# Finishing the last row group on the vector engine: quotient, residual, bn_stats layer norm and its hand-offs to the pool and store queues

A Trainium2 kernel in raw Bass, reviewed for correctness before it was run.

## The reference

~~~python
import numpy as np
import jax
import jax.numpy as jnp
def _softmax(x, axis=-1):
    return jax.nn.softmax(x, axis=axis)
def _gelu(x):
    return jax.nn.gelu(x, approximate=True)
def _silu(x):
    return jax.nn.silu(x)
def _sigmoid(x):
    return jax.nn.sigmoid(x)
def _layernorm(x, axis=-1, eps=1e-5):
    m = jnp.mean(x, axis=axis, keepdims=True)
    v = jnp.var(x, axis=axis, keepdims=True)
    return (x - m) / jnp.sqrt(v + eps)
def _scatter_add(tgt, idx, src, axis=0):
    return tgt.at[idx].add(src)
def _segment_sum(src, seg, n):
    return jax.ops.segment_sum(src, seg, n)
kernel_name = 'mk_adj_resnorm_d1_adj_256_247aac'
def setup_inputs(seed: int = 0):
    np.random.seed(seed)
    _w = jnp.asarray
    def _rec_inputs():
        import jax
        import jax.numpy as jnp
        _gk = jax.random.key(seed)
        x = -0.0005207 + 1.001 * jax.random.normal(jax.random.fold_in(_gk, 1), (8192, 256), jnp.float32)
        _w = (1.0 + jnp.arange(8192, dtype=jnp.float32)) ** -0.5
        _w = _w / _w.mean()
        _pij = jnp.clip(0.00390625 * _w[:, None] * _w[None, :], 0.0, 1.0)
        _a = jax.random.uniform(jax.random.fold_in(_gk, 2), (8192, 8192)) < _pij
        _af = _a.astype(jnp.float32)
        adj = _af
        return x, adj
    x, adj = _rec_inputs()
    def _L0_gnn_setup():
        import jax, jax.numpy as jnp
        import numpy as np
        N = 8192
        IN_DIM = 512
        HID = 256
        REL_DIM = 256
        key = jax.random.key(seed)
        ks = jax.random.split(key, 8)
        s = 1.0 / np.sqrt(IN_DIM)
        return {'relation': jax.random.normal(ks[0], (N, REL_DIM), dtype=jnp.float32), 'context': jax.random.normal(ks[1], (N, IN_DIM), dtype=jnp.float32), 'adj_tensor': jax.random.randint(ks[2], (N, N), 0, 2).astype(jnp.float32), 'W_common': jax.random.normal(ks[3], (HID, IN_DIM), dtype=jnp.float32) * s, 'w_left': jax.random.normal(ks[4], (HID,), dtype=jnp.float32) * (1.0 / np.sqrt(HID)), 'b_left': jax.random.normal(ks[5], (), dtype=jnp.float32) * 0.01, 'w_right': jax.random.normal(ks[6], (HID,), dtype=jnp.float32) * (1.0 / np.sqrt(HID)), 'b_right': jax.random.normal(ks[7], (), dtype=jnp.float32) * 0.01}
    _L0_gnn_all = _L0_gnn_setup()
    _L0_gnn_in = {k: v for k, v in _L0_gnn_all.items() if k in ('context', 'W_common', 'w_left', 'b_left', 'w_right', 'b_right', )}
    del _L0_gnn_all
    return {
        "x": x,
        "adj": adj,
        "L0_gnn_context": _L0_gnn_in["context"],
        "L0_gnn_W_common": _L0_gnn_in["W_common"],
        "L0_gnn_w_left": _L0_gnn_in["w_left"],
        "L0_gnn_b_left": _L0_gnn_in["b_left"],
        "L0_gnn_w_right": _L0_gnn_in["w_right"],
        "L0_gnn_b_right": _L0_gnn_in["b_right"],
    }
def reference(x, adj, L0_gnn_context, L0_gnn_W_common, L0_gnn_w_left, L0_gnn_b_left, L0_gnn_w_right, L0_gnn_b_right):
    import jax
    import jax.numpy as jnp
    def _L0_gnn_ref(relation, context, adj_tensor, W_common, w_left, b_left, w_right, b_right):
        import jax, jax.numpy as jnp
        import numpy as np
        N = 8192
        IN_DIM = 512
        HID = 256
        REL_DIM = 256
        in_fts = context @ W_common.T
        left = in_fts @ w_left + b_left
        right = in_fts @ w_right + b_right
        logits = left[:, None] + right[None, :]
        logits = jnp.where(logits >= 0, logits, 0.2 * logits)
        logits = jnp.where(adj_tensor <= 0.0, -jnp.inf, logits)
        coefs = jax.nn.softmax(logits, axis=-1)
        x = coefs @ relation
        return jax.nn.relu(x)
    x = _layernorm(x + _L0_gnn_ref(x, L0_gnn_context, adj, L0_gnn_W_common, L0_gnn_w_left, L0_gnn_b_left, L0_gnn_w_right, L0_gnn_b_right), axis=-1)
    return x
_drawn_inputs = setup_inputs
def setup_inputs(seed=0):
    import zlib
    import numpy as np
    out = dict(_drawn_inputs(seed))
    spreads = {}
    factors = {}
    for name, (base, spread) in spreads.items():
        noise = np.random.default_rng([zlib.crc32(name.encode()), seed]).standard_normal(out[name].shape)
        drawn = base * np.exp(spread * noise) if base else spread * noise
        out[name] = jnp.asarray(drawn.astype(out[name].dtype))
    for name, factor in factors.items():
        out[name] = (out[name] * factor).astype(out[name].dtype)
    return out
~~~

## The kernel before

This version passed the check below.

~~~python
import math
import concourse.bass as bass
from concourse import mybir
from contextlib import ExitStack
F32 = mybir.dt.float32
F16 = mybir.dt.float16
I32 = mybir.dt.int32
ALU = mybir.AluOpType
ACT = mybir.ActivationFunctionType
AX = mybir.AxisListType
def build(nc, x, adj, ctx_in, w_common, w_left, b_left, w_right, b_right, out):
    N, D = x.shape
    CIN = ctx_in.shape[1]
    HID = w_common.shape[0]
    P = 128
    Q = 4
    B = P // Q
    NQ = N // Q
    JB = NQ // B
    NS = N // B
    SG = P // B
    NG = N // P
    XL = D + 8
    XW = XL
    NB = 4
    NY = 4
    CT = 8
    NCH = JB // CT
    XCH = [(0, 16), (16, 32), (32, 48), (48, 56), (56, 64)]
    NX = len(XCH)
    SW = 8
    LB = 4
    NLB = NG // LB
    LW = LB * SG
    NPL = 12
    NHI = 2
    HB = JB // 2
    WSCALE = 2.0 ** 10
    FSCALE = 2.0 ** 14
    PSCALE = 2.0 ** 15
    KEEP = 2.0 ** 126
    BIG = 2.0 ** 100
    SPREAD = 10.0
    SLOPE = 0.2
    EPS = 1e-5
    FLOOR = -1e28
    GEN = 19
    stack = ExitStack()
    with stack:
        def sb(name, shape, dt=F32):
            return stack.enter_context(nc.sbuf_tensor(name, shape, dt))
        def sem(name):
            return stack.enter_context(nc.semaphore(name))
        X = sb("X", [P, JB, XW])
        T = sb("T", [P, 2, JB, P])
        xs2 = sb("xs2", [P, HB, D])
        strip = sb("strip", [P, NB, NQ])
        gw = sb("gw", [P, NQ])
        arow = sb("arow", [P, NS])
        ident = sb("ident", [P, P])
        ones = sb("ones", [B, P])
        R = sb("R", [P, Q, B])
        r = sb("r", [P, JB])
        E = sb("E", [P, JB + LW])
        Et = sb("Et", [P, JB + LW])
        word = sb("word", [P, JB + LW])
        L = sb("L", [P, LB, SG])
        F = sb("F", [P, JB])
        Fx = sb("Fx", [P, JB])
        SS = sb("SS", [P, JB // SW])
        rT = sb("rT", [P, JB])
        wcol = sb("wcol", [P, 2, HID // P])
        bias = sb("bias", [P, 2])
        small = sb("small", [P, 80])
        y = xs2[:, 0:NY, :]
        xrow = xs2[:, NY:NY + 2, :]
        junk_row = xs2[:, NY + 2, :]
        lctx01 = gw[:, :].rearrange("p (g k) -> p g k", k=CIN)
        lctx = xs2[:, 8:16, :].rearrange("p j d -> p (j d)").rearrange("p (g k) -> p g k", k=CIN)
        ljunk = xs2[:, 16:20, :].rearrange("p j d -> p (j d)").rearrange("p (b k) -> p b k", k=CIN)
        Xflat = X[:, :, :].rearrange("p j w -> p (j w)")
        X16 = Xflat.bitcast(F16).rearrange("p (j w) -> p j w", w=2 * XW)
        T16 = T[:, :, :, :].rearrange("p b j m -> p (b j m)").bitcast(F16).rearrange(
            "p (b j m e) -> p b j m e", b=2, j=JB, e=2)
        word16 = word[:, :].bitcast(F16).rearrange("p (j e) -> p j e", e=2)
        Thalf = [T[:, o, :, :].rearrange("p j m -> p (j m)") for o in range(2)]
        CW = CT * CIN
        ctx_home = [Thalf[1][:, 0:CW], Thalf[1][:, CW:2 * CW], Thalf[0][:, 0:CW], Thalf[0][:, CW:2 * CW]]
        ctx_home += [Xflat[:, c * CW:(c + 1) * CW] for c in range(4)]
        cstage = [home.rearrange("p (t k) -> p t k", k=CIN) for home in ctx_home]
        xs1 = Thalf[1].rearrange("p (j d) -> p j d", d=D)
        W = strip[:, 3, 0:2 * CIN].rearrange("p (h k) -> p h k", h=2)
        wrep = strip[:, 3, 2 * CIN:2 * CIN + 4 * P].rearrange("p (c h m) -> p c h m", c=2, h=2)
        def xrows(j, n=1):
            half = xs2 if j < HB else xs1
            rows = half[:, j % HB:j % HB + n, :]
            return rows if n > 1 else rows.rearrange("p j d -> p (j d)")
        order = list(range(JB - 1, -1, -1))
        when = {j: i for i, j in enumerate(order)}
        cut = [0, 44, JB - NPL, JB]
        mx2, ssx = small[:, 0:2], small[:, 2:3]
        amx = small[:, 4:7]
        cap, flag, zero, warm = (small[:, c:c + 1] for c in range(8, 12))
        pe2, sc = small[:, 14:15], small[:, 15:16]
        half = small[:, 16:17].bitcast(I32)
        power = small[:, 17:18]
        mnq, m1, mn, nmax, c4 = small[:, 18:19], small[:, 19:20], small[:, 20:21], small[:, 21:22], small[:, 22:26]
        nb1, nb2 = small[:, 26:27], small[:, 27:28]
        mxc, diag = small[0:3, 28:29], small[0:3, 29:32]
        c1, c2, bsum = small[:, 64:65], small[:, 65:66], small[:, 74:75]
        l4, S4 = small[:, 66:70], small[:, 70:74]
        lw = slice(JB, JB + LW)
        def st(c, o):
            return small[:, 32 + 8 * o + c:33 + 8 * o + c]
        psum2 = stack.enter_context(nc.psum_tensor("ps", [P, 2, 512], F32))
        ps = [psum2[:, i, :] for i in range(2)]
        pt = stack.enter_context(nc.psum_tensor("pt", [P, 512], F32))
        vl = stack.enter_context(nc.psum_tensor("vl", [P, CIN], F32))
        tab = stack.enter_context(nc.psum_tensor("tab", [P, NQ], F32))
        gw16 = gw[:, :].bitcast(F16)
        s_id = sem("identity_ready")
        s_one = sem("ones_ready")
        s_w = sem("weights_in")
        s_wc = sem("weight_vectors_in")
        s_b = sem("biases_in")
        s_ctx = [sem(f"context_in{s}") for s in range(NCH)]
        s_lc = sem("group_context_in")
        s_const = sem("selectors_ready")
        s_ld = sem("left_dots_done")
        s_lm = sem("left_by_strip_ready")
        s_lb = sem("left_on_all_quadrants")
        s_la = sem("left_read")
        s_lx = sem("left_exponent_ready")
        s_le = sem("left_exponentials_ready")
        s_lw = sem("left_word_steps")
        s_x = [sem(f"x_in{c}") for c in range(NX)]
        s_wrep = sem("w_replicated")
        s_v = sem("v_ready")
        s_dot = sem("dots_done")
        s_lr = sem("right_ready")
        s_stat = sem("r_extremes_by_partition")
        s_bc = sem("maxima_transposed")
        s_dg = sem("maxima_on_diagonal")
        s_all = sem("maxima_on_all_partitions")
        s_amx = sem("maxima_copied")
        s_set = sem("vector_setup_steps")
        s_arg = sem("exponents_ready")
        s_exp = sem("exponentials_ready")
        s_word = sem("word_steps")
        s_gt = sem("general_table_steps")
        s_tab = sem("tables_ready")
        s_ss = sem("x_square_sums")
        s_sc = sem("x_scale_steps")
        s_Fx = sem("x_factors_ready")
        s_xh = sem("x_high_ready")
        s_xl = sem("x_low_ready")
        s_xf = sem("x_scaled_in_place")
        s_xp = sem("x_low_ready_by_pool")
        s_one_col = sem("ones_column_steps")
        s_adj = [sem(f"adj_in{b}") for b in range(NB)]
        s_m = sem("mask_or_exponentials_ready")
        s_p = sem("words_masked")
        s_t = sem("words_transposed")
        s_mm = sem("products_done")
        s_z = sem("general_exponents_ready")
        s_gen = sem("general_steps")
        s_pack = sem("general_pack_steps")
        s_wrel = sem("general_first_exponential")
        s_xr = [sem(f"xrow_in{o}") for o in range(2)]
        s_rd = sem("reciprocal_ready")
        s_y = sem("quotient_ready")
        s_res = sem("residual_ready")
        s_nm = sem("mean_ready")
        s_var = sem("variance_ready")
        s_ve = sem("variance_eps_ready")
        s_rstd = sem("rstd_ready")
        s_nmr = sem("shift_ready")
        s_out = sem("rows_normalised")
        s_store = [sem(f"rows_stored{o}") for o in range(NY)]
        block = stack.enter_context(nc.Block())
        def strip_quarter(queue, n, q):
            queue.dma_start(strip[q * B:(q + 1) * B, n % NB, :], adj[n * B:(n + 1) * B, q * NQ:(q + 1) * NQ],
                            max_dma_last_dim=NQ).then_inc(s_adj[n % NB], 16)
        def x_quarter(queue, c, q):
            j0, j1 = XCH[c]
            queue.dma_start(xrows(j0, j1 - j0)[q * B:(q + 1) * B, :, :].rearrange("p (a b) d -> p a (b d)", b=2),
                            x[q * NQ + j0 * B:q * NQ + j1 * B, :].rearrange("(a p b) d -> p a (b d)", p=B, b=2)).then_inc(s_x[c], 16)
        @block.sync
        def _(sp):
            def load_strip(n):
                for q in (0, 2, 1, 3):
                    strip_quarter(sp, n, q)
            def store(g):
                sp.wait_ge(s_out, g + 1)
                sp.dma_start(out[g * P:(g + 1) * P, :], y[:, g % NY, :]).then_inc(s_store[g % NY], 16)
            def load_xrow(g):
                if g >= 2:
                    sp.wait_ge(s_res, g - 1)
                sp.dma_start(xrow[:, g % 2, :], x[g * P:(g + 1) * P, :]).then_inc(s_xr[g % 2], 16)
            def load_left_rows(b):
                rows = ctx_in[b * LB * P:(b + 1) * LB * P, :].rearrange("(g p) k -> p g k", p=P)
                sp.dma_start(lctx01 if b < 2 else lctx, rows).then_inc(s_lc, 16)
            def load_context(c):
                sp.dma_start(cstage[c], ctx_in.rearrange("(p j) k -> p j k", p=P)[:, c * CT:(c + 1) * CT, :]).then_inc(
                    s_ctx[c], 16)
            sp.dma_start(W, w_common.rearrange("(p h) k -> p h k", p=P)).then_inc(s_w, 16)
            for c, v in enumerate((w_right, w_left)):
                sp.dma_start(wcol[:, c, :], v.rearrange("(p h) -> p h", p=P)).then_inc(s_wc, 16)
            for c in range(2):
                load_context(c)
            load_left_rows(0)
            for c in range(2, NCH):
                load_context(c)
            for c, v in enumerate((b_right, b_left)):
                sp.dma_start(bias[:, c:c + 1], v.broadcast_to([P, 1])).then_inc(s_b, 16)
            sp.wait_ge(s_v, 2)
            for n in range(NB):
                for q in (0, 1):
                    strip_quarter(sp, n, q)
            sp.wait_ge(s_dot, 2 * CT)
            for c in range(NX):
                for q in (0, 1):
                    x_quarter(sp, c, q)
            sp.wait_ge(s_ld, LB)
            load_left_rows(1)
            for n in range(NS):
                g, k = divmod(n, SG)
                if n + NB < NS:
                    sp.wait_ge(s_t, n + 1)
                    load_strip(n + NB)
                if n == 2 * NB - 1:
                    sp.wait_ge(s_xl, JB - NPL)
                    sp.wait_ge(s_xp, NPL)
                    for h in range(2):
                        load_xrow(h)
                if n % LW == 12 and n // LW + 2 < NLB:
                    b = n // LW + 2
                    sp.wait_ge(s_ld, LB * b)
                    load_left_rows(b)
                if k == 2 and g >= 2:
                    load_xrow(g)
                if k == 2 and g >= 3:
                    store(g - 3)
            for g in range(NG - 3, NG):
                store(g)
            for o in range(NY):
                sp.wait_ge(s_store[o], 16 * (NG // NY))
        @block.gpsimd
        def _(pool):
            nc.gpsimd.memset(ident[:, :], 0.0).then_inc(s_id, 1)
            nc.gpsimd.memset(ones[:, :], 1.0).then_inc(s_one, 1)
            nc.gpsimd.memset(power, -0.5).then_inc(s_one, 1)
            nc.gpsimd.memset(zero, 0.0).then_inc(s_one, 1)
            pool.wait_ge(s_id, 1)
            nc.gpsimd.affine_select(out=ident[:, :], in_=ident[:, :], compare_op=ALU.not_equal, fill=1.0, base=0,
                                    pattern=[[-1, P]], channel_multiplier=1).then_inc(s_id, 1)
            pool.wait_ge(s_Fx, 1)
            pool.wait_ge(s_xl, JB - NPL)
            XB = 4
            for j in range(NPL - XB, -1, -XB):
                rows = xrows(j, XB)
                pool.wait_ge(s_xh, when[j] + 1)
                nc.gpsimd.tensor_tensor(rows, rows,
                                        Fx[:, j:j + XB].rearrange("p (j c) -> p j c", c=1).broadcast_to([P, XB, D]),
                                        ALU.mult).then_inc(s_xf, 1)
                pool.wait_ge(s_xf, (NPL - j) // XB)
                nc.gpsimd.tensor_tensor(X16[:, j:j + XB, XL:XL + D], rows, X16[:, j:j + XB, 0:D],
                                        ALU.subtract).then_inc(s_xp, XB)
            pool.wait_ge(s_one, 2)
            for g in range(NG):
                o = g % NY
                pool.wait_ge(s_var, g + 1)
                nc.gpsimd.tensor_scalar(st(4, o), st(3, o), 1.0 / D, EPS, ALU.mult, ALU.add).then_inc(s_ve, 1)
                pool.wait_ge(s_ve, g + 1)
                nc.gpsimd.tensor_tensor(st(5, o), st(4, o), power, ALU.pow).then_inc(s_rstd, 1)
                pool.wait_ge(s_rstd, g + 1)
                nc.gpsimd.tensor_tensor(st(6, o), st(2, o), st(5, o), ALU.mult).then_inc(s_nmr, 1)
        @block.tensor
        def _(pe):
            pe.wait_ge(s_w, 16)
            pe.wait_ge(s_wrep, 1)
            for c, v in enumerate((ps[0], vl)):
                for h in range(2):
                    m = nc.tensor.matmul(v[:, 0:CIN], wrep[:, c, h, :], W[:, h, :], start=(h == 0), stop=(h == 1))
                m.then_inc(s_v, 1)
            def spread_left(b):
                pe.wait_ge(s_lm, b + 1)
                if b >= 2:
                    pe.wait_ge(s_la, b - 1)
                nc.tensor.matmul(pt[:, 0:LW], R[:, :, :].rearrange("p q i -> p (q i)"),
                                 L[:, :, :].rearrange("p g s -> p (g s)"), start=True, stop=True).then_inc(s_lb, 1)
            pe.wait_ge(s_const, 3)
            spread_left(0)
            pe.wait_ge(s_id, 2)
            pe.wait_ge(s_one, 2)
            pe.wait_ge(s_stat, 2)
            nc.tensor.transpose(pt[0:2, P:2 * P], mx2, ident[:, :]).then_inc(s_bc, 1)
            pe.wait_ge(s_dg, 1)
            nc.tensor.matmul(pt[:, 2 * P:2 * P + 2], ones[0:2, :], diag[0:2, 0:2], start=True, stop=True).then_inc(s_all, 1)
            pe.wait_ge(s_sc, 1)
            nc.tensor.transpose(pt[0:1, P:2 * P], ssx, ident[:, :]).then_inc(s_bc, 1)
            pe.wait_ge(s_dg, 2)
            nc.tensor.matmul(pt[:, 2 * P:2 * P + 1], ones[0:1, :], mxc[0:1, :], start=True, stop=True).then_inc(s_all, 1)
            pe.wait_ge(s_one_col, 2)
            for g in range(NG):
                o = g % 2
                pe.wait_ge(s_t, (g + 1) * SG)
                if g >= 2:
                    pe.wait_ge(s_y, g - 1)
                for i, jb in enumerate(order if g == 0 else range(JB)):
                    hi, lo = T16[:, o, jb, :, 1], T16[:, o, jb, :, 0]
                    if g == 0:
                        pe.wait_ge(s_xh, i + 1)
                    nc.tensor.matmul(ps[o][:, 0:D + 1], hi, X16[:, jb, 0:D + 1], start=(i == 0), stop=False)
                    if g > 0:
                        nc.tensor.matmul(ps[o][:, 0:D + 1], hi, X16[:, jb, XL:XL + D + 1], start=False, stop=False)
                    m = nc.tensor.matmul(ps[o][:, 0:D + 1], lo, X16[:, jb, 0:D + 1], start=False,
                                         stop=(g > 0 and i == JB - 1))
                    if i == JB // 4 and g % LB == 2 and g // LB + 1 < NLB:
                        spread_left(g // LB + 1)
                if g == 0:
                    for i, jb in enumerate(order):
                        if jb < NPL:
                            pe.wait_ge(s_xp, NPL - jb)
                        else:
                            pe.wait_ge(s_xl, when[jb] + 1)
                        m = nc.tensor.matmul(ps[o][:, 0:D + 1], T16[:, o, jb, :, 1], X16[:, jb, XL:XL + D + 1],
                                             start=False, stop=(i == JB - 1))
                m.then_inc(s_mm, 1)
        @block.scalar
        def _(act):
            act.wait_ge(s_one, 3)
            nc.scalar.activation(warm, zero, ACT.Exp)
            act.wait_ge(s_ctx[NCH - 2], 16)
            act.wait_ge(s_v, 2)
            for n in range(NB):
                for q in (2, 3):
                    strip_quarter(nc.scalar, n, q)
            for c in range(1):
                for q in (2, 3):
                    x_quarter(nc.scalar, c, q)
            act.wait_ge(s_arg, 2)
            nc.scalar.activation(E[:, :], E[:, :], ACT.Exp, scale=1.0 - SLOPE).then_inc(s_exp, 1)
            act.wait_ge(s_arg, 3)
            nc.scalar.activation(F[:, :], F[:, :], ACT.Exp).then_inc(s_exp, 1)
            act.wait_ge(s_set, 2)
            general = act.value_load(flag.bitcast(I32)[0:1, 0:1])
            def rest_of_x(c):
                for q in (2, 3):
                    x_quarter(nc.scalar, c, q)
            def square_sums(c):
                act.wait_ge(s_x[c], 64)
                for j in range(XCH[c][0], XCH[c][1], SW):
                    nc.scalar.activation(Xflat[:, j * XW:j * XW + SW * D], xrows(j, SW).rearrange("p j d -> p (j d)"), ACT.Square,
                                         accum_out=SS[:, j // SW:j // SW + 1]).then_inc(s_ss, 1)
            def high_part(j):
                act.wait_ge(s_Fx, 1)
                nc.scalar.activation(X16[:, j, 0:D], xrows(j), ACT.Copy, scale=Fx[:, j:j + 1]).then_inc(s_xh, 1)
            def left_exponentials(b):
                act.wait_ge(s_lx, b)
                nc.scalar.activation(E[:, lw], E[:, lw], ACT.Exp, scale=1.0 - SLOPE).then_inc(s_le, 1)
            def quotient(g, o, turn):
                act.wait_ge(s_rd, g + 1)
                if not isinstance(turn, int) or turn > 0:
                    act.wait_ge(s_store[o], turn * 16)
                nc.scalar.activation(y[:, o, :], ps[o % 2][:, 0:D], ACT.Relu, scale=st(0, o)).then_inc(s_y, 1)
            def variance(g, o):
                act.wait_ge(s_res, g + 1)
                nc.scalar.activation(st(2, o), st(1, o), ACT.Copy, scale=-1.0 / D).then_inc(s_nm, 1)
                act.wait_ge(s_nm, g + 1)
                if not isinstance(g, int) or g >= 1:
                    act.wait_ge(s_var, g)
                nc.scalar.activation(junk_row, y[:, o, :], ACT.Square, bias=st(2, o),
                                     accum_out=st(3, o)).then_inc(s_var, 1)
            def normalise(g, o):
                act.wait_ge(s_nmr, g + 1)
                nc.scalar.activation(y[:, o, :], y[:, o, :], ACT.Identity, scale=st(5, o),
                                     bias=st(6, o)).then_inc(s_out, 1)
            def keep(n):
                s = strip[:, n % NB, :]
                act.wait_ge(s_adj[n % NB], 64 * (n // NB + 1))
                nc.scalar.activation(s, s, ACT.Relu, scale=KEEP).then_inc(s_m, 1)
            def exponentials(n, b):
                s = strip[:, b, :]
                act.wait_ge(s_z, n + 1)
                nc.scalar.activation(gw[:, :], s, ACT.Exp, bias=nb2, scale=-SLOPE * BIG).then_inc(s_wrel, 1)
                nc.scalar.activation(s, s, ACT.Exp, bias=nb1, scale=-BIG).then_inc(s_m, 1)
            def general_steps(it):
                for u in range(NY):
                    for k in range(SG):
                        late = not isinstance(it, int) or it * NY + u >= 2
                        o, turn = (u + 2) % NY, it - (1 if u < 2 else 0)
                        if late and k == 1:
                            quotient(it * NY + u - 2, o, turn)
                        if late and k == 2:
                            variance(it * NY + u - 2, o)
                        if late and k == 3:
                            normalise(it * NY + u - 2, o)
                        exponentials((it * NY + u) * SG + k, k % NB)
            with act.If(general == 0):
                rest_of_x(1)
                keep(0)
                keep(1)
                rest_of_x(2)
                keep(2)
                keep(3)
                rest_of_x(3)
                square_sums(0)
                rest_of_x(4)
                for c in range(1, NX):
                    square_sums(c)
                for n in range(NB, NS):
                    g, k = divmod(n, SG)
                    if k == 3 and g >= 2:
                        quotient(g - 2, (g - 2) % NY, (g - 2) // NY)
                    if k == 0 and g >= 3:
                        variance(g - 3, (g - 3) % NY)
                    if k == 1 and g >= 3:
                        normalise(g - 3, (g - 3) % NY)
                    if n < NB + 3:
                        for j in order[cut[n - NB]:cut[n - NB + 1]]:
                            high_part(j)
                    keep(n)
                    if n % LW == 0:
                        left_exponentials(n // LW)
                variance(NG - 3, (NG - 3) % NY)
                normalise(NG - 3, (NG - 3) % NY)
            with act.Else():
                for c in range(1, NX):
                    rest_of_x(c)
                for c in range(NX):
                    square_sums(c)
                for j in order:
                    high_part(j)
                general_steps(0)
                general_steps(1)
                with act.Fori(2, NG // NY) as it:
                    general_steps(it)
            for g in range(NG - 2, NG):
                quotient(g, g % NY, g // NY)
                variance(g, g % NY)
                normalise(g, g % NY)
        @block.vector
        def _(dve):
            dve.wait_ge(s_wc, 32)
            for c in range(2):
                for h in range(2):
                    m = nc.vector.tensor_copy(wrep[:, c, h, :], wcol[:, c, h:h + 1].broadcast_to([P, P]))
            m.then_inc(s_wrep, 1)
            dve.wait_ge(s_id, 2)
            nc.vector.tensor_reduce(R[:, 0, :], ident[:, :].rearrange("p (q i) -> p i q", q=Q), AX.X,
                                    ALU.add).then_inc(s_const, 1)
            nc.vector.tensor_reduce(S4, ident[:, :].rearrange("p (q i) -> p q i", q=Q), AX.X, ALU.add).then_inc(s_const, 1)
            dve.wait_ge(s_const, 1)
            nc.vector.tensor_copy(R[:, 1:Q, :], R[:, 0:1, :].broadcast_to([P, Q - 1, B])).then_inc(s_const, 1)
            def left_dot(b, q, rows, junk):
                nc.vector.scalar_tensor_tensor(out=junk, in0=rows[:, q, :], scalar=1.0, in1=vl[:, :], op0=ALU.mult,
                                               op1=ALU.mult, accum_out=l4[:, q:q + 1]).then_inc(s_ld, 1)
            def left_by_strip(b):
                dve.wait_ge(s_ld, b * LB + LB)
                nc.vector.tensor_tensor(L[:, :, :], l4.rearrange("p (g c) -> p g c", c=1).broadcast_to([P, LB, SG]),
                                        S4.rearrange("p (c s) -> p c s", c=1).broadcast_to([P, LB, SG]),
                                        ALU.mult).then_inc(s_lm, 1)
            dve.wait_ge(s_v, 1)
            for c in range(NCH):
                dve.wait_ge(s_ctx[c], 16)
                for t in range(CT):
                    j = c * CT + t
                    if j >= 4:
                        dve.wait_ge(s_dot, j - 3)
                    k = j % 4
                    nc.vector.scalar_tensor_tensor(out=tab[:, k * CIN:(k + 1) * CIN], in0=cstage[c][:, t, :], scalar=1.0,
                                                   in1=ps[0][:, 0:CIN], op0=ALU.mult, op1=ALU.mult,
                                                   accum_out=r[:, j:j + 1]).then_inc(s_dot, 1)
                if c == 2:
                    dve.wait_ge(s_dot, (c + 1) * CT)
                    dve.wait_ge(s_v, 2)
                    dve.wait_ge(s_lc, 16)
                    for q in range(LB):
                        left_dot(0, q, lctx01, tab[:, q * CIN:(q + 1) * CIN])
                    dve.wait_ge(s_const, 3)
                    left_by_strip(0)
            rmax, nrmin = amx[:, 0:1], amx[:, 1:2]
            dve.wait_ge(s_b, 32)
            nc.vector.tensor_tensor(bsum, bias[:, 0:1], bias[:, 1:2], ALU.add).then_inc(s_set, 1)
            dve.wait_ge(s_dot, JB)
            nc.vector.tensor_reduce(mx2[:, 0:1], r[:, :], AX.X, ALU.max).then_inc(s_stat, 1)
            nc.vector.tensor_reduce(mx2[:, 1:2], r[:, :], AX.X, ALU.min, negate=True).then_inc(s_stat, 1)
            nc.vector.transpose(rT[:, :].rearrange("p (c h) -> p h c", h=NHI),
                                r[:, :].rearrange("p (c h) -> p h c", h=NHI)).then_inc(s_lr, 1)
            dve.wait_ge(s_bc, 1)
            nc.vector.tensor_reduce(mxc[0:2, :], pt[0:2, P:2 * P], AX.X, ALU.max).then_inc(s_amx, 1)
            dve.wait_ge(s_amx, 1)
            nc.vector.tensor_scalar(diag[0:2, 0:2], ident[0:2, 0:2], mxc[0:2, :], None, ALU.mult).then_inc(s_dg, 1)
            dve.wait_ge(s_all, 1)
            nc.vector.tensor_copy(amx[:, 0:2], pt[:, 2 * P:2 * P + 2]).then_inc(s_amx, 1)
            dve.wait_ge(s_amx, 2)
            dve.wait_ge(s_set, 1)
            nc.vector.tensor_tensor(c1, bsum, nrmin, ALU.subtract).then_inc(s_amx, 1)
            nc.vector.scalar_tensor_tensor(out=cap, in0=rmax, scalar=-1.0, in1=nrmin, op0=ALU.mult,
                                           op1=ALU.subtract).then_inc(s_amx, 1)
            nc.vector.tensor_scalar(E[:, 0:JB], r[:, :], nrmin, -1.0, ALU.add, ALU.mult).then_inc(s_arg, 1)
            dve.wait_ge(s_amx, 4)
            dve.wait_ge(s_lb, 1)
            nc.vector.tensor_scalar(E[:, lw], pt[:, 0:LW], c1, 0.0, ALU.add, ALU.min).then_inc(s_amx, 1)
            dve.wait_ge(s_amx, 5)
            nc.vector.tensor_scalar(E[:, lw], E[:, lw], cap, None, ALU.max).then_inc(s_arg, 1)
            dve.wait_ge(s_lr, 1)
            nc.vector.tensor_scalar(F[:, :], rT[:, :], rmax, None, ALU.subtract).then_inc(s_arg, 1)
            nc.vector.tensor_scalar(flag.bitcast(I32), cap, -SPREAD, None, ALU.is_lt).then_inc(s_set, 1)
            nc.vector.tensor_tensor(c2, bsum, rmax, ALU.add).then_inc(s_amx, 1)
            dve.wait_ge(s_exp, 1)
            nc.vector.tensor_scalar(Et[:, :].bitcast(I32), E[:, :].bitcast(I32), -8192, None,
                                    ALU.bitwise_and).then_inc(s_word, 1)
            dve.wait_ge(s_word, 1)
            nc.vector.tensor_tensor(E[:, :], E[:, :], Et[:, :], ALU.subtract).then_inc(s_word, 1)
            nc.vector.tensor_scalar(word16[:, :, 1], Et[:, :], WSCALE, None, ALU.mult).then_inc(s_word, 1)
            dve.wait_ge(s_word, 2)
            nc.vector.tensor_scalar(word16[:, :, 0], E[:, :], WSCALE, None, ALU.mult).then_inc(s_word, 1)
            dve.wait_ge(s_word, 4)
            def table():
                nc.vector.transpose(tab[:, :].rearrange("p (c j) -> p j c", c=B),
                                    word[:, 0:JB].rearrange("p (j c) -> p j c", c=1).broadcast_to([P, JB, B])).then_inc(
                    s_tab, 1)
            table()
            nc.vector.tensor_copy(arow[:, 0:LW], word[:, lw]).then_inc(s_tab, 1)
            dve.wait_ge(s_tab, 2)
            dve.wait_ge(s_set, 2)
            dve.wait_ge(s_exp, 2)
            general = dve.value_load(flag.bitcast(I32)[0:1, 0:1])
            def second_left_dots():
                dve.wait_ge(s_lc, 32)
                for q in range(LB):
                    left_dot(1, q, lctx01, Thalf[0][:, q % 2 * CIN:(q % 2 + 1) * CIN])
                    if q < LB - 1:
                        dve.wait_ge(s_ld, LB + q)
                left_by_strip(1)
            def x_factors():
                dve.wait_ge(s_ss, JB // SW)
                nc.vector.tensor_reduce(ssx, SS[:, :], AX.X, ALU.max).then_inc(s_sc, 1)
                nc.vector.tensor_scalar(X16[:, :, D], F[:, :], FSCALE, None, ALU.mult).then_inc(s_one_col, 1)
                dve.wait_ge(s_bc, 2)
                nc.vector.tensor_reduce(mxc[0:1, :], pt[0:1, P:2 * P], AX.X, ALU.max).then_inc(s_dg, 1)
                dve.wait_ge(s_one_col, 1)
                nc.vector.scalar_tensor_tensor(out=X16[:, :, XL + D], in0=F[:, :], scalar=FSCALE, in1=X16[:, :, D],
                                               op0=ALU.mult, op1=ALU.subtract).then_inc(s_one_col, 1)
                dve.wait_ge(s_all, 2)
                nc.vector.tensor_scalar(half, pt[:, 2 * P:2 * P + 1].bitcast(I32), 24, None,
                                        ALU.logical_shift_right).then_inc(s_sc, 1)
                dve.wait_ge(s_sc, 2)
                nc.vector.tensor_scalar(pe2.bitcast(I32), half, 64, None, ALU.add).then_inc(s_sc, 1)
                nc.vector.tensor_scalar(sc.bitcast(I32), half, -1, 204, ALU.mult, ALU.add).then_inc(s_sc, 1)
                dve.wait_ge(s_sc, 3)
                nc.vector.tensor_scalar(pe2.bitcast(I32), pe2.bitcast(I32), 23, None,
                                        ALU.logical_shift_left).then_inc(s_sc, 1)
                dve.wait_ge(s_sc, 4)
                nc.vector.tensor_scalar(sc.bitcast(I32), sc.bitcast(I32), 23, None,
                                        ALU.logical_shift_left).then_inc(s_sc, 1)
                dve.wait_ge(s_sc, 6)
                nc.vector.tensor_scalar(Fx[:, :], F[:, :], sc, None, ALU.mult).then_inc(s_Fx, 1)
            def low_part(j):
                dve.wait_ge(s_xh, when[j] + 1)
                nc.vector.scalar_tensor_tensor(out=X16[:, j, XL:XL + D], in0=xrows(j), scalar=Fx[:, j:j + 1],
                                               in1=X16[:, j, 0:D], op0=ALU.mult, op1=ALU.subtract).then_inc(s_xl, 1)
            def general_tables():
                nc.vector.memset(F[:, :], 1.0).then_inc(s_gt, 1)
                nc.vector.tensor_scalar(word[:, 0:JB], r[:, :], rmax, -1.0 / BIG, ALU.subtract, ALU.mult).then_inc(s_gt, 1)
                dve.wait_ge(s_amx, 6)
                nc.vector.tensor_scalar(arow[:, 0:LW], pt[:, 0:LW], c2, None, ALU.add).then_inc(s_gt, 1)
                dve.wait_ge(s_gt, 3)
                table()
                dve.wait_ge(s_tab, 3)
            def left_step(b, k, fast=True):
                if not fast and isinstance(b, int) and b == 1 and k <= 11:
                    return
                if 7 <= k < 7 + LB:
                    q = k - 7
                    if q == 0:
                        dve.wait_ge(s_lc, (b + 1) * 16)
                    dve.wait_ge(s_ld, b * LB + q - 1)
                    left_dot(b, q, lctx01 if isinstance(b, int) and b == 1 else lctx, ljunk[:, q % 2, :])
                if k == 11:
                    left_by_strip(b)
                if k == 13:
                    dve.wait_ge(s_lb, b + 1)
                    if fast:
                        nc.vector.tensor_scalar(E[:, lw], pt[:, 0:LW], c1, 0.0, ALU.add, ALU.min).then_inc(s_la, 1)
                        dve.wait_ge(s_la, b)
                        nc.vector.tensor_scalar(E[:, lw], E[:, lw], cap, None, ALU.max).then_inc(s_lx, 1)
                    else:
                        a = arow[:, b * LW:(b + 1) * LW] if isinstance(b, int) else arow[:, bass.ds(b * LW, LW)]
                        nc.vector.tensor_scalar(a, pt[:, 0:LW], c2, None, ALU.add).then_inc(s_la, 1)
                if k == 14 and fast:
                    dve.wait_ge(s_le, b)
                    nc.vector.tensor_scalar(Et[:, lw].bitcast(I32), E[:, lw].bitcast(I32), -8192, None,
                                            ALU.bitwise_and).then_inc(s_lw, 1)
                    dve.wait_ge(s_lw, b * 4 - 3)
                    nc.vector.tensor_tensor(E[:, lw], E[:, lw], Et[:, lw], ALU.subtract).then_inc(s_lw, 1)
                    a16 = arow[:, b * LW:(b + 1) * LW].bitcast(F16).rearrange("p (j e) -> p j e", e=2)
                    nc.vector.tensor_scalar(a16[:, :, 1], Et[:, lw], WSCALE, None, ALU.mult).then_inc(s_lw, 1)
                    dve.wait_ge(s_lw, b * 4 - 2)
                    nc.vector.tensor_scalar(a16[:, :, 0], E[:, lw], WSCALE, None, ALU.mult).then_inc(s_lw, 1)
                if k == 15:
                    if fast:
                        dve.wait_ge(s_lw, b * 4)
                    else:
                        dve.wait_ge(s_la, b)
            def masked(n):
                s = strip[:, n % NB, :]
                dve.wait_ge(s_m, n + 1)
                nc.vector.scalar_tensor_tensor(out=s, in0=tab[:, :], scalar=arow[:, n:n + 1], in1=s, op0=ALU.max,
                                               op1=ALU.min).then_inc(s_p, 1)
            def general_weights(n, b, use):
                s = strip[:, b, :]
                s16 = s.bitcast(F16).rearrange("p (c e) -> p c e", e=2)
                hi = gw16[:, 0:NQ]
                an = arow[:, n:n + 1] if isinstance(n, int) else arow[:, bass.ds(n, 1)]
                step = [0]
                def chain(m):
                    m.then_inc(s_gen, 1)
                    step[0] += 1
                    dve.wait_ge(s_gen, n * GEN + step[0])
                dve.wait_ge(s_adj[b], use * 64)
                chain(nc.vector.scalar_tensor_tensor(out=s, in0=s, scalar=0.0, in1=tab[:, :], op0=ALU.is_le,
                                                     op1=ALU.max))
                chain(nc.vector.tensor_reduce(mnq, s, AX.X, ALU.min))
                for q in range(Q):
                    chain(nc.vector.tensor_copy(c4[0:B, q:q + 1], mnq[q * B:(q + 1) * B, :]))
                chain(nc.vector.tensor_reduce(m1[0:B, :], c4[0:B, :], AX.X, ALU.min))
                for q in range(Q):
                    chain(nc.vector.tensor_copy(mn[q * B:(q + 1) * B, :], m1[0:B, :]))
                chain(nc.vector.scalar_tensor_tensor(out=mnq, in0=mn, scalar=-BIG, in1=an, op0=ALU.mult, op1=ALU.add))
                chain(nc.vector.scalar_tensor_tensor(out=mn, in0=mnq, scalar=SLOPE, in1=mnq, op0=ALU.mult, op1=ALU.max))
                chain(nc.vector.tensor_scalar(nmax, mn, FLOOR, -1.0, ALU.max, ALU.mult))
                chain(nc.vector.tensor_tensor(nb1, an, nmax, ALU.add))
                nc.vector.scalar_tensor_tensor(out=nb2, in0=an, scalar=SLOPE, in1=nmax, op0=ALU.mult,
                                               op1=ALU.add).then_inc(s_z, 1)
                dve.wait_ge(s_m, n + 1)
                dve.wait_ge(s_wrel, n + 1)
                chain(nc.vector.tensor_tensor(s, s, gw[:, :], ALU.max))
                chain(nc.vector.tensor_scalar(hi, s, PSCALE, None, ALU.mult))
                chain(nc.vector.scalar_tensor_tensor(out=s, in0=s, scalar=PSCALE, in1=hi, op0=ALU.mult,
                                                     op1=ALU.subtract))
                chain(nc.vector.tensor_copy(s16[:, :, 0], s))
                assert step[0] == GEN
                nc.vector.tensor_copy(s16[:, :, 1], hi).then_inc(s_p, 1)
            def transposed(n, b, g, o, k):
                if k == 0 and (not isinstance(g, int) or g >= 2):
                    dve.wait_ge(s_mm, g - 1)
                dve.wait_ge(s_p, n + 1)
                nc.vector.transpose(T[:, o, :, k * B:(k + 1) * B].rearrange("p (a e) i -> p a e i", e=2),
                                    strip[:, b, :].rearrange("p (a i e) -> p a e i", i=B, e=2)).then_inc(s_t, 1)
            def reciprocal(g, o):
                dve.wait_ge(s_mm, g + 1)
                nc.vector.reciprocal(st(0, o), ps[o % 2][:, D:D + 1]).then_inc(s_rd, 1)
            def residual(g, o, turn):
                dve.wait_ge(s_y, g + 1)
                dve.wait_ge(s_xr[o % 2], turn * 16)
                nc.vector.scalar_tensor_tensor(out=y[:, o, :], in0=y[:, o, :], scalar=pe2, in1=xrow[:, o % 2, :],
                                               op0=ALU.mult, op1=ALU.add, accum_out=st(1, o)).then_inc(s_res, 1)
            def finish(g, o, turn, k):
                if k == 0:
                    reciprocal(g, o)
                if k == 1:
                    residual(g, o, turn)
            def general_steps(it, more=True):
                for u in range(NY):
                    g = it * NY + u
                    for k in range(SG):
                        general_weights(g * SG + k, k % NB, it * (NY * SG // NB) + (u * SG + k) // NB + 1)
                        transposed(g * SG + k, k % NB, g, u % 2, k)
                        if not isinstance(it, int) or g >= 2:
                            finish(g - 2, (u + 2) % NY, it * (NY // 2) + u // 2, k)
                        if more:
                            left_step(it + 1, u * SG + k, False)
            with dve.If(general == 0):
                masked(0)
                for n in range(NS):
                    g, k = divmod(n, SG)
                    if n % LW == LW - 1 and n + 1 < NS:
                        left_step(n // LW + 1, n % LW)
                    if n + 1 < NS and n >= 2 * SG:
                        masked(n + 1)
                    if n < SG - 1:
                        masked(n + 1)
                    if n == SG:
                        x_factors()
                        dve.wait_ge(s_Fx, 1)
                        for j in order[cut[0]:cut[1]]:
                            low_part(j)
                        masked(n)
                        for j in order[cut[1]:cut[2]]:
                            low_part(j)
                        dve.wait_ge(s_xl, JB - NPL)
                    transposed(n, n % NB, g, g % 2, k)
                    if SG <= n < 2 * SG:
                        masked(n + 1)
                    if n // LW + 1 < NLB and n % LW < LW - 1:
                        left_step(n // LW + 1, n % LW)
                    if g >= 2:
                        finish(g - 2, (g - 2) % NY, g // 2, k)
            with dve.Else():
                second_left_dots()
                general_tables()
                x_factors()
                dve.wait_ge(s_Fx, 1)
                for j in order[0:JB - NPL]:
                    low_part(j)
                dve.wait_ge(s_xl, JB - NPL)
                general_steps(0)
                general_steps(1)
                with dve.Fori(2, NG // NY - 1) as it:
                    general_steps(it)
                general_steps(NG // NY - 1, more=False)
            for g in range(NG - 2, NG):
                for k in range(2):
                    finish(g, g % NY, g // 2 + 1, k)
_INS = ["x", "adj", "L0_gnn_context", "L0_gnn_W_common", "L0_gnn_w_left", "L0_gnn_b_left", "L0_gnn_w_right",
        "L0_gnn_b_right"]
def kernel(**inputs):
    import numpy as _np
    import concourse.bacc as _bacc
    from concourse import mybir as _mybir
    from concourse.bass_utils import run_bass_kernel_spmd as _run
    nc = _bacc.Bacc("TRN2", target_bir_lowering=False, num_devices=1)
    arrays, args = {}, []
    for name in _INS:
        a = _np.ascontiguousarray(inputs[name])
        if a.ndim == 0:
            a = a.reshape(1)
        arrays[f"in_{name}_dram"] = a
        args.append(nc.dram_tensor(f"in_{name}_dram", a.shape, _mybir.dt.from_np(a.dtype), kind="ExternalInput").ap())
    shape = inputs["x"].shape
    args.append(nc.dram_tensor("out_dram", shape, _mybir.dt.float32, kind="ExternalOutput").ap())
    build(nc, *args)
    r = _run(nc, [arrays], core_ids=[0])
    return r.results[0]["out_dram"]
~~~

## The change

After the last matmul group, the tail used to bounce between the vector, scalar and pool engines for reciprocal, quotient, residual, variance, rstd, shift and normalise. The change keeps group NG-1 almost wholly on the vector engine. It does relu and division in one `tensor_scalar` out of PSUM, then the residual, `bn_stats`/`bn_aggr` for mean and variance, and one subtract-multiply, with a single pool `pow` for the inverse square root. The scalar engine and the pool loop now stop after group NG-2, which shortens the exposed tail.

~~~diff
--- before.py
+++ after.py
@@ -70,9 +70,9 @@
         SS = sb("SS", [P, JB // SW])
         rT = sb("rT", [P, JB])
         wcol = sb("wcol", [P, 2, HID // P])
         bias = sb("bias", [P, 2])
-        small = sb("small", [P, 80])
+        small = sb("small", [P, 96])
         y = xs2[:, 0:NY, :]
         xrow = xs2[:, NY:NY + 2, :]
         junk_row = xs2[:, NY + 2, :]
         lctx01 = gw[:, :].rearrange("p (g k) -> p g k", k=CIN)
@@ -106,8 +106,9 @@
         power = small[:, 17:18]
         mnq, m1, mn, nmax, c4 = small[:, 18:19], small[:, 19:20], small[:, 20:21], small[:, 21:22], small[:, 22:26]
         nb1, nb2 = small[:, 26:27], small[:, 27:28]
         mxc, diag = small[0:3, 28:29], small[0:3, 29:32]
+        stats = small[:, 80:90]
         c1, c2, bsum = small[:, 64:65], small[:, 65:66], small[:, 74:75]
         l4, S4 = small[:, 66:70], small[:, 70:74]
         lw = slice(JB, JB + LW)
         def st(c, o):
@@ -174,8 +175,10 @@
         s_var = sem("variance_ready")
         s_ve = sem("variance_eps_ready")
         s_rstd = sem("rstd_ready")
         s_nmr = sem("shift_ready")
+        s_last = sem("last_rows")
+        s_pow = sem("last_power_ready")
         s_out = sem("rows_normalised")
         s_store = [sem(f"rows_stored{o}") for o in range(NY)]
         block = stack.enter_context(nc.Block())
         def strip_quarter(queue, n, q):
@@ -266,16 +269,18 @@
                 pool.wait_ge(s_xf, (NPL - j) // XB)
                 nc.gpsimd.tensor_tensor(X16[:, j:j + XB, XL:XL + D], rows, X16[:, j:j + XB, 0:D],
                                         ALU.subtract).then_inc(s_xp, XB)
             pool.wait_ge(s_one, 2)
-            for g in range(NG):
+            for g in range(NG - 1):
                 o = g % NY
                 pool.wait_ge(s_var, g + 1)
                 nc.gpsimd.tensor_scalar(st(4, o), st(3, o), 1.0 / D, EPS, ALU.mult, ALU.add).then_inc(s_ve, 1)
                 pool.wait_ge(s_ve, g + 1)
                 nc.gpsimd.tensor_tensor(st(5, o), st(4, o), power, ALU.pow).then_inc(s_rstd, 1)
                 pool.wait_ge(s_rstd, g + 1)
                 nc.gpsimd.tensor_tensor(st(6, o), st(2, o), st(5, o), ALU.mult).then_inc(s_nmr, 1)
+            pool.wait_ge(s_last, 5)
+            nc.gpsimd.tensor_tensor(stats[:, 9:10], stats[:, 8:9], power, ALU.pow).then_inc(s_pow, 1)
         @block.tensor
         def _(pe):
             pe.wait_ge(s_w, 16)
             pe.wait_ge(s_wrep, 1)
@@ -435,12 +440,11 @@
                 general_steps(0)
                 general_steps(1)
                 with act.Fori(2, NG // NY) as it:
                     general_steps(it)
-            for g in range(NG - 2, NG):
-                quotient(g, g % NY, g // NY)
-                variance(g, g % NY)
-                normalise(g, g % NY)
+            quotient(NG - 2, (NG - 2) % NY, (NG - 2) // NY)
+            variance(NG - 2, (NG - 2) % NY)
+            normalise(NG - 2, (NG - 2) % NY)
         @block.vector
         def _(dve):
             dve.wait_ge(s_wc, 32)
             for c in range(2):
@@ -657,8 +661,26 @@
                 dve.wait_ge(s_y, g + 1)
                 dve.wait_ge(s_xr[o % 2], turn * 16)
                 nc.vector.scalar_tensor_tensor(out=y[:, o, :], in0=y[:, o, :], scalar=pe2, in1=xrow[:, o % 2, :],
                                                op0=ALU.mult, op1=ALU.add, accum_out=st(1, o)).then_inc(s_res, 1)
+            def last_rows(g, o, turn):
+                reciprocal(g, o)
+                dve.wait_ge(s_xr[o % 2], turn * 16)
+                dve.wait_ge(s_store[o], (g // NY) * 16)
+                dve.wait_ge(s_rd, g + 1)
+                nc.vector.tensor_scalar(y[:, o, :], ps[o % 2][:, 0:D], st(0, o), 0.0, ALU.mult, ALU.max).then_inc(s_last, 1)
+                dve.wait_ge(s_last, 1)
+                nc.vector.scalar_tensor_tensor(out=y[:, o, :], in0=y[:, o, :], scalar=pe2, in1=xrow[:, o % 2, :],
+                                               op0=ALU.mult, op1=ALU.add).then_inc(s_last, 1)
+                dve.wait_ge(s_last, 2)
+                nc.vector.bn_stats(stats[:, 0:6], y[:, o, :]).then_inc(s_last, 1)
+                dve.wait_ge(s_last, 3)
+                nc.vector.bn_aggr(stats[:, 6:8], stats[:, 0:6]).then_inc(s_last, 1)
+                dve.wait_ge(s_last, 4)
+                nc.vector.tensor_scalar(stats[:, 8:9], stats[:, 7:8], EPS, None, ALU.add).then_inc(s_last, 1)
+                dve.wait_ge(s_pow, 1)
+                nc.vector.tensor_scalar(y[:, o, :], y[:, o, :], stats[:, 6:7], stats[:, 9:10], ALU.subtract,
+                                        ALU.mult).then_inc(s_out, 1)
             def finish(g, o, turn, k):
                 if k == 0:
                     reciprocal(g, o)
                 if k == 1:
@@ -711,11 +733,11 @@
                 general_steps(1)
                 with dve.Fori(2, NG // NY - 1) as it:
                     general_steps(it)
                 general_steps(NG // NY - 1, more=False)
-            for g in range(NG - 2, NG):
-                for k in range(2):
-                    finish(g, g % NY, g // 2 + 1, k)
+            reciprocal(NG - 2, (NG - 2) % NY)
+            residual(NG - 2, (NG - 2) % NY, NG // 2)
+            last_rows(NG - 1, (NG - 1) % NY, NG // 2)
 _INS = ["x", "adj", "L0_gnn_context", "L0_gnn_W_common", "L0_gnn_w_left", "L0_gnn_b_left", "L0_gnn_w_right",
         "L0_gnn_b_right"]
 def kernel(**inputs):
     import numpy as _np
~~~

## The check

The check is the build for the chip, then a run in the instruction-level simulator with its race detector on. The run must end, and the outputs must be finite and agree with the reference within bounds. The ways it can end:

A. it passes
B. a data race: two accesses to the same memory (SBUF, PSUM or DRAM) that nothing orders, a PSUM bank conflict among them
C. a semaphore race: a wait that different increments can meet, or an increment or clear that is not ordered with a wait and can change what the wait sees
D. deadlock or hang: instructions wait on each other for ever, whether the build finds the cycle, the simulator stops, or the run times out
E. NaN or inf turns up in an output or on the way
F. wrong values: finite, but they differ from the reference by more than the check allows
G. a read of memory that was never written or still holds another tile's data, or an access out of bounds
H. the build refuses the kernel: no space, an operand or instruction that the hardware rules do not allow, or a check of the builder such as low-precision accumulation
I. the chip stops the program with an error

## The review, before the run

Constants: NG = 64 and NY = 4. The last group is g = 63, with y slot 3, PSUM `ps[1]` and xrow slot 1.

**`s_out` (highest risk).** Before, only the scalar engine raised it, in `normalise`. Now the scalar engine raises it 63 times (g = 0..62) and the vector engine once, at the end of `last_rows`. The total of 64 matches the last `sp.wait_ge(s_out, g + 1)`.

The intermediate waits need the increments to arrive in a fixed order:
- `store(62)` waits for 63. That should mean `normalise(62)` is done, but 62 scalar increments plus the vector one also make 63.
- The final vector instruction waits on `s_pow` 1. Pool raises that after `s_last` 5 and after its own g = 62 work, so it follows `variance(62)` through `s_var` 63.
- `normalise(62)` starts from `s_nmr` 63, and neither Pool nor DVE ever waits for it to finish.
- `dve.wait_ge(s_store[o], (g // NY) * 16)` is slot 3 at 240, which is store(59). That covers waits up to 60.
- Waits 61 and 62 are closed because `variance(62)` follows `normalise(61)` in the scalar stream.
- Wait 63 is open. No `dve.wait_ge(s_out, NG - 1)` precedes the vector increment.

By time, `normalise(62)` should finish well ahead, during group 63's roughly 190 matmuls. The simulated values would therefore probably be right. By order alone, the vector increment is concurrent with both the 63rd scalar increment and the SP wait. If it came first, store(62) would read `y[:, 2, :]` before normalisation.

Other semaphores with several sources do not have this shape. `s_adj` and `s_x` are waited for at the full sum, and the next `s_adj` round is issued only after `s_t`.

**`s_last`, `s_pow`.** There are five vector increments. DVE waits for 1 to 4, Pool waits for 5, and Pool raises `s_pow` once. Safe.

**Counts that shrank.** `s_y`, `s_var`, `s_nmr` and `s_res` now end at 63. PE needs `s_y` 62 at most, `load_xrow(63)` needs `s_res` 62, and Pool needs `s_var` 63. No deadlock. The SP loop issues store(59) at g = 62, k = 2, so the new `s_store` wait is reachable.

**y slot 3.** The `s_store` wait at 240 orders the overwrite after store(59). The in-place steps are separated by `s_last` and `s_pow`. Safe.

**xrow slot 1.** The wait `turn * 16` with turn 32 matches 32 odd-group loads. Safe.

**PSUM.** `reciprocal(63)` waits for `s_mm` 64 before DVE reads `ps[1]`. Any `quotient(62)` still running reads `ps[0]`, a different bank. Safe under the bank × quadrant rule of the Trainium skill's PSUM page.

**`st(0, 3)`.** Its earlier reader, `quotient(59)`, is ordered by `s_y` 60. `dve.wait_ge(s_rd, g + 1)` covers the same-engine use. Safe.

**Space and indices.** `stats` is columns 80:90 of the widened `small` and overlaps nothing. SBUF sums to about 211,900 bytes per partition, under the roughly 208 KiB (212,992 bytes) given on the Trainium skill's SBUF page. All 8 PSUM banks were already in use, and no bank is added.

**Uninitialised reads.** `bn_stats` writes six columns and `bn_aggr` writes mean and variance. Column 8 comes from DVE and column 9 from Pool. Each is written before it is read.

**Numerics.** The reference uses population variance, which `bn_aggr` is taken to give. `max(ps * rec, 0)` equals the old Relu with scale. Then (var + eps)^-0.5 and (y - mean) * rstd match the reference. Both branches leave only groups 62 and 63 for the common tail.

Least trust: the shared `s_out` at the wait for 63.

A 0.19, B 0.06, C 0.67, D 0.01, E 0.01, F 0.02, G 0.01, H 0.03, I 0.00

Forecast: C.

## The result

The version failed with a semaphore race.

~~~text
SemaphoreRace: DVE (I-22467) increments semaphore 174:rows_normalised from 63 to 64 and is not ordered after SP (I-1629)'s wait for it >= 63, which can be met by Activation (I-16444) (incremented it to 63) and also by this update: on hardware the wait may pass after either.
~~~

## The repair

A later version passed the same check. Against the failing version:

~~~diff
--- before.py
+++ after.py
@@ -663,6 +663,7 @@
                 nc.vector.scalar_tensor_tensor(out=y[:, o, :], in0=y[:, o, :], scalar=pe2, in1=xrow[:, o % 2, :],
                                                op0=ALU.mult, op1=ALU.add, accum_out=st(1, o)).then_inc(s_res, 1)
             def last_rows(g, o, turn):
+                dve.wait_ge(s_out, g)
                 reciprocal(g, o)
                 dve.wait_ge(s_xr[o % 2], turn * 16)
                 dve.wait_ge(s_store[o], (g // NY) * 16)
~~~

## Why

**The fault.** The change splits the increments of `s_out` between two engines. Before it, only the scalar engine raised the semaphore, once per group in `normalise`, so its value followed group order. After it, the scalar stream ends with `normalise(NG - 2, (NG - 2) % NY)`. The 64th increment now comes from the vector engine, on the last `tensor_scalar` of `last_rows`, which ends `ALU.mult).then_inc(s_out, 1)`.

The reader still relies on one ordered producer. In `store`, `sp.wait_ge(s_out, g + 1)` takes the value g + 1 to mean that groups 0 to g are normalised. With NG = 64, the wait for 63 belongs to `store(62)`. It can reach 63 in two ways:
- 63 scalar increments, for groups 0 to 62, which is what is meant;
- 62 scalar increments plus the vector one, with group 62 not yet normalised.

**What orders the vector increment.** The last vector instruction waits for `s_pow`. Pool raises that after its loop over groups 0 to 62 and after `s_last` reaches 5. The loop's g = 62 trip waits for `s_var` at 63, so `variance(62)` has finished, and `normalise(61)` precedes that in the scalar stream. This closes the waits for 61 and 62.

`normalise(62)` is different. It starts from `s_nmr` at 63, and no instruction on Pool or DVE waits for its completion. Also, `dve.wait_ge(s_store[o], (g // NY) * 16)` with o = 3 asks for 240, which is the store of group 59 and says nothing of group 62.

**The message.** The simulated order was the harmless one: Activation took the count to 63 and DVE took it "from 63 to 64". The checker objects that the DVE increment is not ordered after SP's wait, and by the code nothing puts it after `normalise(62)` either. SP's wait for 63 "can be met by Activation (I-16444) (incremented it to 63) and also by this update". By value, that wait is `store(62)`, the Activation increment is `normalise(62)`, and the DVE one is the only vector increment of `s_out`.

**The repair.** One line opens `last_rows`: `dve.wait_ge(s_out, g)`, with g = 63. DVE has not yet raised `s_out` at that point, so only 63 scalar increments can satisfy the wait. The vector increment therefore always comes after `normalise(62)`, and a value of 63 or more always includes it. SP may pass after 63 or 64, and both are now safe. This is a cure, not a silenced check.

It cannot deadlock. `normalise(62)` depends on `residual(62)`, which stands before `last_rows` in the vector stream.

The rest of the change has nothing to do with the fault: `bn_stats`, `stats`, `s_last`, `s_pow`, the shorter Pool loop and the widened `small`. They stayed as they were in the version that passed.

**Not settled.** The wait also holds back `reciprocal(63)`, and no timing is shown. Placing it just before the final `tensor_scalar`, or giving the last group its own semaphore, should also order the hand-off (both not run).

## On a chip

By the code, it could do harm: if the vector increment came before `normalise(62)` finished, `store(62)` would send out `y[:, 2, :]` un-normalised or partly normalised, with no error to show it. The Trainium skill's big-picture architecture page says that engines run in parallel and synchronise only through semaphores, and here none orders the two. Group 62's tail can run beside group 63's matmuls, which the vector increment has to wait for, so the bad order looks unlikely, but no timing and no chip run is shown.

## The review in hindsight

The forecast was right, and so was the cause. The deciding step was to stop at neither the matching total of 64 nor the plausible timing, and to ask of each wait value which sets of increments could reach it: "62 scalar increments plus the vector one also make 63." It then followed the vector instruction's dependencies back through `s_pow`, `s_last`, `s_var` and `s_store`. That closed the waits for 61 and 62 and left 63 open.

It also named the missing line, "No `dve.wait_ge(s_out, NG - 1)` precedes the vector increment." The repair is that wait, since g is 63 there. Its remark that the simulated values would probably be right agrees with the message, where Activation reached 63 first. The other places it called safe stayed unchanged in the version that passed.

## What to carry to other kernels

When one increment of a counting semaphore moves to another engine, a matching total is not enough. For every wait value, list which sets of increments can reach it. The new engine's increment must be ordered after all the increments that an earlier wait value stands for. Check that something ahead of the new increment waits for them; here it was a wait on the same semaphore for 63, a value that the scalar increments alone could reach at that point. Likely timing, even with a group of matmuls to wait for, did not satisfy the checker here.
